# A change to a kernel

A Trainium2 kernel in raw Bass. Each change is traced through the code before it is run; then its result is given, and at the end why.

## The inputs

From the reference program:

~~~python
kernel_name = 'mk_sandwich_d1_jaxref_r4_d6cbc8'
~~~

The reference program's inputs, by name, type and shape:

~~~text
L0_attn_x: float32 [4, 1024, 256]
L0_attn_W_in: float32 [512, 256]
L0_attn_conv_w: float32 [256, 3]
L0_attn_W_x: float32 [96, 256]
L0_attn_W_dt: float32 [256, 64]
L0_attn_b_dt: float32 [256]
L0_attn_A_log: float32 [256, 16]
L0_attn_D_param: float32 [256]
L0_attn_W_C: float32 [256, 16]
L0_attn_W_out: float32 [256, 256]
L0_ffn_gate_w: float32 [8, 256]
L0_ffn_W1: float32 [8, 256, 1024]
L0_ffn_b1: float32 [8, 1024]
L0_ffn_W2: float32 [8, 1024, 256]
L0_ffn_b2: float32 [8, 256]
L0_ffn_sW1: float32 [256, 1024]
L0_ffn_sb1: float32 [1024]
L0_ffn_sW2: float32 [1024, 256]
L0_ffn_sb2: float32 [256]
~~~

## The kernel

This version passes the check below. Parts that the changes do not touch are left out, as marked.

~~~python
import concourse.bass as bass
from concourse import mybir
from contextlib import ExitStack
T, D, F, E, NB, TB = 4096, 256, 1024, 8, 4, 1024
NTOK = T // 128
ROWS = 256
NTILE = (2 * T + E * (ROWS - 1)) // ROWS
NCOL = NTILE * ROWS // 128
CI, CT, CO, CM8, CTH, CTI, CMH, CEP, CP, CR, CV = 0, 128, 256, 384, 392, 408, 448, 456, 457, 458, 586
CW = 650
class Queues:
    ENGINES = ("tensor", "vector", "scalar", "gpsimd", "sync")
    def __init__(self, sem):
        self.items = {e: [] for e in self.ENGINES}
        self.sems = {e: sem("s_" + e) for e in self.ENGINES}
        self.count = {e: 0 for e in self.ENGINES}
    def op(self, engine, fn, *after):
        self.count[engine] += 1
        self.items[engine].append((fn, after, self.sems[engine], 1))
        return (self.sems[engine], self.count[engine], engine)
    def dma(self, engine, lane, fn, *after):
        lane.count += 16
        self.items[engine].append((fn, after, lane.sem, 16))
        return (lane.sem, lane.count, lane.sem)
    def play(self, engine, eng):
        seen = {}
        for fn, after, sem, n in self.items[engine]:
            for s, value, key in after:
                if seen.get(key, 0) < value:
                    eng.wait_ge(s, value)
                    seen[key] = value
            fn(eng).then_inc(sem, n)
class Lane:
    def __init__(self, sem):
        self.sem, self.count = sem, 0
class Ring:
    def __init__(self, bufs):
        self.bufs, self.free, self.at = bufs, [() for _ in bufs], -1
        self.held = set()
    def take(self):
        assert len(self.held) < len(self.bufs)
        self.at = (self.at + 1) % len(self.bufs)
        while self.at in self.held:
            self.at = (self.at + 1) % len(self.bufs)
        self.held.add(self.at)
        return self.at, self.bufs[self.at], self.free[self.at]
    def give(self, i, *after):
        self.held.discard(i)
        self.free[i] = after
def build(nc, x, W_inT, conv_w, W_xT, W_dtT, b_dt, A_log, D_param, W_CT, W_outT, gate_wT,
          W1, b1, W2, b2, sW1, sb1, sW2, sb2, cst, sel, out):
    f32, bf16, i32, u32 = mybir.dt.float32, mybir.dt.bfloat16, mybir.dt.int32, mybir.dt.uint32
    ALU, ACT, AX = mybir.AluOpType, mybir.ActivationFunctionType, mybir.AxisListType
    x1_d = nc.dram_tensor("x1_d", [T, D], f32, kind="Internal").ap()
    xn_d = nc.dram_tensor("xn_d", [T, D], f32, kind="Internal").ap()
    sh_d = nc.dram_tensor("sh_d", [T, D], f32, kind="Internal").ap()
    z_d = nc.dram_tensor("z_d", [2 * T, D], f32, kind="Internal").ap()
    ctx = ExitStack()
    with ctx:
        def sb(name, shape, dt=f32):
            return ctx.enter_context(nc.sbuf_tensor(name, shape, dt))
        def sem(name):
            return ctx.enter_context(nc.semaphore(name))
        lanes = {}
        def lane(name):
            if name not in lanes:
                lanes[name] = Lane(sem("l_" + name))
            return lanes[name]
        q = Queues(sem)
        op, dma = q.op, q.dma
        C = sb("C", [128, CW])
        SEL = sb("SEL", [96, 16], bf16)
        ident, tri, ones = C[:, CI:CI + 128], C[:, CT:CT + 128], C[:, CO:CO + 128]
# ... lines 74 to 76 left out
        wxz = sb("wxz", [128, 2, 512])
        wx = sb("wx", [128, 2, 176])
        wdc = sb("wdc", [80, 256])
        wout = sb("wout", [128, 2, 256])
        wg = sb("wg", [128, 2, 8])
        cw = sb("cw", [128, 2, 3])
        bdt = sb("bdt", [128, 2])
        nea = sb("nea", [128, 2, 16])
        Dp = sb("Dp", [128, 2])
        s1 = sb("s1", [128, 2, F])
        s2 = sb("s2", [128, 8, D])
        sb1t = sb("sb1t", [128, 8])
        sb2t = sb("sb2t", [128, D])
# ... lines 90 to 94 left out
        stats = sb("stats", [128, 8, 6])
        mv = sb("mv", [128, 8, 2])
        rs = sb("rs", [128, 8])
        nm = sb("nm", [128, 8])
        ARENA = 45060
        arena = sb("arena", [128, ARENA])
        at = [0]
        def cut(n):
# ... lines 103 to 109 stand in the diff
            return a.rearrange("(j p) d -> p j d", p=128)
        nT = cut(2048).rearrange("p (c t) -> p c t", c=2)
# ... lines 112 to 118 stand in the diff
        xcp = TA.rearrange("p (c t) -> p c t", c=2)
# ... lines 120 to 141 stand in the diff
            for h in range(4):
                x_t[b, h] = dma("sync", lane(f"x{h}"), lambda e, h=h: e.dma_start(
                    xnb[:, 2 * h:2 * h + 2, :], rows8(x[b])[:, 2 * h:2 * h + 2, :]), *st["TA"])
        load_x(0)
        load(C[:, :], cst)
        load(cw[:, :, :], conv_w.rearrange("(c p) k -> p c k", p=128))
        t_c = load(wxz[:, :, :], W_inT.rearrange("(c p) e -> p c e", p=128))
        z_wx = op("gpsimd", lambda e: e.memset(wx[:, :, :], 0.0))
        wxv = W_xT.rearrange("(c p) e -> p c e", p=128)
        pieces = [(0, 0, 64), (64, 80, 16)] + [(80 + 32 * g, 64, 16) for g in range(3)]
        for to, fr, n in pieces:
            t_wx = dma("sync", lane("wx"), lambda e, to=to, fr=fr, n=n: e.dma_start(
                wx[:, :, to:to + n], wxv[:, :, fr:fr + n]), z_wx)
        load(wdc[0:64, :], W_dtT, "v")
        load(wdc[64:80, :], W_CT, "v")
        load(bdt[:, :], b_dt, "v")
        load(nea[:, :, :], A_log.rearrange("(c p) n -> p c n", p=128), "v")
        load(SEL[:, :], sel, "v")
        load(Dp[:, :], D_param, "v")
        load(wout[:, :, :], W_outT.rearrange("(c p) e -> p c e", p=128), "v")
        t_v = load(wg[:, :, :], gate_wT.rearrange("(c p) e -> p c e", p=128), "v")
        load(s1[:, :, :], sW1.rearrange("(c p) f -> p c f", p=128), "s")
# ... lines 164 to 186 stand in the diff
                for c in range(2):
                    i, ps, fr = gen.take()
                    for j in range(4):
                        t = op("tensor", lambda e, j=j, c=c, h=h, ps=ps: e.transpose(
# ... lines 191 to 235 stand in the diff
                    for k in range(2):
# ... lines 237 to 248 stand in the diff
                i, ps, fr = gen.take()
                for k in range(2):
                    t = op("tensor", lambda e, sl=sl, k=k, ps=ps: e.matmul(
                        ps[0:80, :], wx[:, k, 0:80], xs[p][:, k, sl],
                        start=k == 0, stop=k == 1), *txs, t_wx, *fr)
                t = op("scalar", lambda e, sl=sl, ps=ps: e.copy(
                    dcb[p][0:80, sl], ps[0:80, :]), t, *st.get(f"dc{p}", ()))
                tdc.append(t)
                gen.give(i, t)
                yield
            r["dc"] = tdc[1]
            v, m = [], []
            for h in range(2):
                sl = slice(512 * h, 512 * h + 512)
# ... lines 263 to 282 stand in the diff
                for k in range(2):
                    tm = op("tensor", lambda e, sl=sl, k=k, ps=ps: e.matmul(
                        ps[0:96, :], wx[:, k, 80:176], xs[p][:, k, sl],
                        start=k == 0, stop=k == 1), *fr)
                tm = op("scalar", lambda e, sl=sl, ps=ps: e.copy(btmp[0][:, sl], ps[0:96, :]), tm, *cv)
# ... lines 288 to 308 stand in the diff
            t1 = op("vector", lambda e: e.tensor_copy(bst[p][0:64, :], btmp[1][0:64, :]), t)
            t = op("vector", lambda e: e.tensor_tensor(
                btmp[0][0:32, :], btmp[1][0:32, :], bst[p][0:32, :], ALU.subtract), t1)
            r["bst"] = op("vector", lambda e: e.tensor_copy(bst[p][0:32, :], btmp[0][0:32, :]), t)
            st["TA"] = (r["bst"],)
            if b + 1 < NB:
# ... lines 315 to 403 stand in the diff
                    for k in range(2):
                        t = op("tensor", lambda e, g=g, j=j, k=k, ps=ps: e.matmul(
# ... lines 406 to 438 stand in the diff
                    t = op("tensor", lambda e, j=j, k=k, ps=ps: e.matmul(
                        ps[:, 8 * j:8 * j + 8], nT[:, k, 128 * j:128 * j + 128], wg[:, k, :],
                        start=k == 0, stop=k == 1), *xt[j // 4], *fr)
            t = op("scalar", lambda e, ps=ps: e.copy(
                lg[:, 8 * b:8 * b + 8, :], ps[:, 0:64].rearrange("p (j e) -> p j e", j=8)), t)
# ... lines 444 to 450 stand in the diff
                hw = []
                for f in range(0, 8, 2):
                    i, ps, fr = gen.take()
                    for a in range(2):
                        for k in range(2):
                            t = op("tensor", lambda e, f=f + a, a=a, k=k, g=g, ps=ps: e.matmul(
                                ps[:, 256 * a:256 * a + 256], s1[:, k, 128 * f:128 * f + 128],
                                nT[:, k, 256 * g:256 * g + 256], start=k == 0, stop=k == 1), t_s, *xt, *fr)
# ... lines 459 to 468 stand in the diff
                    for f in range(8):
# ... lines 470 to 476 stand in the diff
                for j in range(2):
                    t2 = op("vector", lambda e, j=j, ps=ps, O=O: e.tensor_tensor(
                        O[:, j, :], sb2t[:, :], ps[:, 256 * j:256 * j + 256], ALU.add), t, t_s, *fo)
                gen.give(i, t2)
                o = dma("sync", lane(f"sh{io}"), lambda e, g=g, O=O: e.dma_start(
# ... lines 482 to 517 stand in the diff
        at[0] = kept
        oh_at = at[0]
        OHp = cut(2 * 4096).rearrange("p (n m) -> p n m", m=128)
        OHq = cut(2 * 32 * NCOL).rearrange("p (n m) -> p n m", m=NCOL)
        rb = cut(256 * 12)
        at3 = [0]
        def r3(n=256):
            at3[0] += n
# ... lines 526 to 528 left out
        def over_e(a):
            return a.unsqueeze(2).to_broadcast([128, NTOK, 8])
        def over_j(a):
            return a.unsqueeze(1).to_broadcast([128, NTOK, 8])
        pr, oh1, oh2, eq, M, pre, tot, inc = (r3() for _ in range(8))
        mx, z, ix, m1, m2, cnt = (r3(32) for _ in range(6))
        nt, ts, te, bs = (r3(8) for _ in range(4))
        ntb = r3(128)
        te8 = cut(NTILE * 8)
        texf = cut(NTILE)
        posi, qi, pi = (cut(64).bitcast(i32) for _ in range(3))
        posf, qf, pf = cut(64), cut(64), cut(64)
# ... lines 541 to 564 left out
        for x8 in range(8):
            t2 = dve(lambda e, x8=x8: e.tensor_tensor_scan(
# ... lines 567 to 580 left out
        t2 = dve(lambda e: e.tensor_tensor(pre, pre, inc, ALU.add), t2)
        t2 = dve(lambda e: e.tensor_tensor(pre, pre, tot, ALU.subtract), t2)
# ... lines 583 to 593 left out
        for h in range(4):
            sl = slice(16 * h, 16 * h + 16)
# ... lines 596 to 603 left out
            for n in range(16 * h, 16 * h + 16):
                t2 = op("tensor", lambda e, n=n: e.matmul(
# ... lines 606 to 608 left out
        for _ in fill:
            pass
        t = dve(lambda e: e.tensor_scalar(vt, TAB, float(2 * T), None, ALU.add), t2)
        t_v2 = dve(lambda e: e.tensor_copy(ids[:, :], vt), t)
        t_idg = dve(lambda e: e.tensor_scalar(idg[:, :], ids[:, :], T - 1, None, ALU.bitwise_and), t_v2)
        t = dve(lambda e: e.tensor_tensor(z, m1, m2, ALU.add))
        t = dve(lambda e: e.reciprocal(z, z), t)
        dve(lambda e: e.tensor_tensor(wts[:, 0, :], m1, z, ALU.mult), t)
        t_w = dve(lambda e: e.tensor_tensor(wts[:, 1, :], m2, z, ALU.mult), t)
        w1v = W1.rearrange("e (c p) f -> e p c f", p=128)
        w2v = W2.rearrange("e (c p) h -> e p c h", p=128)
        NW = 2
        ringW = Ring([(cut(2048).rearrange("p (c f) -> p c f", c=2),
                       cut(2048).rearrange("p (c h) -> p c h", c=8), cut(8), cut(256)) for _ in range(NW)])
        ringG = Ring([cut(512).rearrange("p (j d) -> p j d", j=2) for _ in range(3)])
        ringX = Ring([cut(512).rearrange("p (c t) -> p c t", c=2) for _ in range(2)])
        ringH = Ring([cut(2048).rearrange("p (f t) -> p f t", f=8) for _ in range(2)])
        ringY = Ring([cut(512).rearrange("p (j d) -> p j d", j=2) for _ in range(3)])
        pX, pH, pY = Ring(PS[0:2]), Ring(PS[3:6]), Ring(PS[6:8])
        done = [(q.sems[e], q.count[e], e) for e in ("tensor", "scalar", "vector")]
        regs = {}
        def read(i):
            def fn(e):
# ... lines 632 to 638 stand in the diff
            iw, W, fw = ringW.take()
# ... lines 640 to 648 stand in the diff
                t = dma("gpsimd", lane(f"G{ig}"), lambda e, g=g, j=j: e.indirect_dma_start(
                    g[:, j, :], None, xn_d,
                    bass.IndirectOffsetOnAxis(ap=idg[:, 2 * i + j:2 * i + j + 1].bitcast(u32), axis=0)),
                    t_idg, *fg, *last)
            G[i] = (ig, g, t)
        def turn(i):
            ig, g, t_g = G[i]
            ix_, ps, fr = pX.take()
            for c in range(2):
                for j in range(2):
                    t = op("tensor", lambda e, c=c, j=j, ps=ps, g=g: e.transpose(
                        ps[:, 256 * c + 128 * j:256 * c + 128 * j + 128], g[:, j, 128 * c:128 * c + 128],
                        ident), t_g, *done, *fr)
# ... lines 662 to 668 stand in the diff
            weights(i)
        for i in range(3):
            gather(i)
        turn(0)
        scat = []
        for i in range(NTILE):
            iw, (w1, w2, bb1, bb2), t_wt = Ws[i]
            ixs, xT, t_x = XT[i]
            ih, h, fh = ringH.take()
            hw = []
            for f in range(0, 8, 2):
                ip, ps, fr = pH.take()
                for a in range(2):
                    for k in range(2):
                        t = op("tensor", lambda e, f=f + a, a=a, k=k, ps=ps, w1=w1, xT=xT: e.matmul(
                            ps[:, 256 * a:256 * a + 256], w1[:, k, 128 * f:128 * f + 128], xT[:, k, :],
                            start=k == 0, stop=k == 1), t_x, t_wt, *fr)
                for a in range(2):
                    t2 = op("scalar", lambda e, f=f + a, a=a, ps=ps, h=h, bb1=bb1: e.activation(
                        h[:, f, :], ps[:, 256 * a:256 * a + 256], ACT.Gelu, bias=bb1[:, f:f + 1]), t, t_wt, *fh)
                    hw.append(t2)
                pH.give(ip, t2)
# ... lines 691 to 693 left out
            ip, ps, fr = pY.take()
# ... lines 695 to 701 left out
            for j in range(2):
                t2 = op("vector", lambda e, j=j, ps=ps, y=y, bb2=bb2: e.tensor_tensor(
# ... lines 704 to 726 left out
        def load_l(b):
            il, (XX, S), fl = Lb[b]
            rows = slice(TB * b, TB * (b + 1))
            dma("sync", lane(f"L{il}"), lambda e, rows=rows, S=S: e.dma_start(
                S, rows8(sh_d[rows, :])), *done, *R[b]["sh"], *fl)
            Lb[b] += (dma("sync", lane(f"L{il}"), lambda e, rows=rows, XX=XX: e.dma_start(
                XX, rows8(x1_d[rows, :])), *R[b]["stored"], *fl),)
        for b in range(3):
            load_l(b)
        for b in range(NB):
            if b == 3:
                Lb[b] = ringL.take()
                load_l(b)
            il, (XX, S), fl, t_l = Lb[b]
            sw = []
            for g in range(4):
                iz, Z, fz = ringZ.take()
                for k in range(2):
                    r0 = T * k + TB * b + 256 * g
                    t_z = dma("scalar" if k else "sync", lane(f"Z{iz}"), lambda e, k=k, Z=Z, r0=r0: e.dma_start(
                        Z[k], rows8(z_d[r0:r0 + 256, :])), *scat, *last, *fz)
                for j in range(2 * g, 2 * g + 2):
                    n = 8 * b + j
                    for k in range(2):
                        t = dve(lambda e, j=j, n=n, k=k, S=S, Z=Z: e.scalar_tensor_tensor(
                            S[:, j, :], Z[k][:, j % 2, :], wts[:, k, n:n + 1], S[:, j, :], ALU.mult, ALU.add),
# ... lines 753 to 759 stand in the diff
                t = dve(lambda e, XX=XX, S=S, sl=sl: e.tensor_tensor(
                    XX[:, sl, :], XX[:, sl, :], S[:, sl, :], ALU.add), w[4 * h + 3], t_l)
                outs.append(dma("sync", lane(f"out{h}"), lambda e, b=b, XX=XX, sl=sl: e.dma_start(
                    rows8(out[b])[:, sl, :], XX[:, sl, :]), t))
            ringL.give(il, *outs)
        block = ctx.enter_context(nc.Block())
        @block.tensor
        def _(eng):
            q.play("tensor", eng)
        @block.vector
        def _(eng):
            q.play("vector", eng)
        @block.scalar
        def _(eng):
            q.play("scalar", eng)
        @block.gpsimd
        def _(eng):
            q.play("gpsimd", eng)
        @block.sync
        def _(eng):
            q.play("sync", eng)
            for ln in lanes.values():
                eng.wait_ge(ln.sem, ln.count)
def kernel(**inputs):
# ... lines 784 to 809 left out
    A, Fp = "L0_attn_", "L0_ffn_"
# ... lines 811 to 828 left out
~~~

## The check

Each version is built for the chip and then run in the instruction-level simulator with its race detector on. The run must end, and the outputs must be finite and agree with the reference within bounds. A version can fail by a data race, a semaphore race, a deadlock, NaN or inf, wrong values, a read of memory that it has not written, or a refusal by the build. The simulator fills memory that was never written with NaN and refuses most reads of bytes that still belong to an earlier tile. The race detector takes semaphore waits and drains, with what follows from them, as order. Queue order serves between TensorE's matmuls and transposes, except in the row-tile case below; on another engine it does not order a compute instruction's write after an earlier compute instruction's read, whatever the distance. It also counts as data races, when nothing orders them, two engines on one PSUM bank and 32-partition quadrant, reads included; two matmuls from different row tiles of one tiling mode into one bank and quadrant; and two Pool instructions in which different Q7 cores both read or both write the same 16 partitions, the cores being counted from each operand's start partition. A wait on an engine's compute instruction covers its earlier compute instructions. Most reads of SBUF or PSUM bytes last written under another tensor's name are refused, padding included.

## Change 1, to the kernel above

~~~diff
--- before.py
+++ after.py
@@ -103,7 +103,8 @@
             at[0] += n
             assert at[0] <= ARENA, at[0]
             return arena[:, at[0] - n:at[0]]
-        PS = [ctx.enter_context(nc.psum_tensor(f"ps{i}", [128, 512], f32)) for i in range(8)]
+        PSUM = ctx.enter_context(nc.psum_tensor("psum", [128, 8 * 512], f32))
+        PS = [PSUM[:, 512 * i:512 * i + 512] for i in range(8)]
         def load(dst, src, name="w"):
             return dma("sync", lane(name), lambda e: e.dma_start(dst, src))
         def rows8(a):
@@ -112,7 +113,7 @@
         hT = cut(2048).rearrange("p (f t) -> p f t", f=8)
         ringO = Ring([cut(512).rearrange("p (j d) -> p j d", j=2) for _ in range(2)])
         kept = at[0]
-        X = cut(2048).rearrange("p (j d) -> p j d", j=8)
+        ringX1 = Ring([cut(512).rearrange("p (j d) -> p j d", j=2) for _ in range(2)])
         TA = cut(2052)
         TBb = cut(2048)
         xnb = TA[:, 0:2048].rearrange("p (j d) -> p j d", j=8)
@@ -120,22 +121,23 @@
         btmp = [TA[0:96, 0:1024], TA[0:96, 1024:2048]]
         xnT = TBb.rearrange("p (c t) -> p c t", c=2)
         spt = xnT
-        dbl = [[cut(2048).rearrange("p (c t) -> p c t", c=2) for _ in range(2)] for _ in range(3)]
-        xs, dts, us = dbl
+        xs, dts = [[cut(2048).rearrange("p (c t) -> p c t", c=2) for _ in range(2)] for _ in range(2)]
+        us = cut(2048).rearrange("p (c t) -> p c t", c=2)
         zsl = [cut(2048).rearrange("p (j d) -> p j d", j=8) for _ in range(2)]
         dcb = [cut(1024) for _ in range(2)]
         bst = [cut(512).bitcast(bf16) for _ in range(2)]
-        ringA = Ring([cut(1024) for _ in range(2)])
+        ringA = Ring([cut(1024) for _ in range(4)])
         ringB = Ring([cut(1024) for _ in range(2)])
-        ringS = Ring([cut(1024) for _ in range(5)])
+        ringS = Ring([cut(1024) for _ in range(6)])
         PA, PB = cut(2048), cut(2048)
         yb = PA.rearrange("p (c t) -> p c t", c=2)
+        nb = PA.rearrange("p (j d) -> p j d", j=8)
         gb = PB.rearrange("p (j d) -> p j d", j=8)
         Cs = cut(1024)
         gen = Ring(PS[6:8])
-        bbr = Ring([PS[0:2], PS[2:4]])
-        ssum = PS[4:6]
-        st = {"ln": (), "TA": (), "TB": (), "PA": (), "PB": (), "hT": (), "Cs": (), "X": (), "nT": ()}
+        bbr = Ring([PSUM[:, 0:1024], PSUM[:, 1024:2048]])
+        ssum = PSUM[:, 2048:3072]
+        st = {"ln": (), "TA": (), "TB": (), "PA": (), "PB": (), "hT": (), "Cs": (), "nT": (), "u": [(), ()]}
         R = {}
         x_t = {}
         def load_x(b):
@@ -164,23 +166,27 @@
         load(s2[:, :, :], sW2.rearrange("(c p) h -> p c h", p=128), "s")
         load(sb1t[:, :], sb1, "s")
         t_s = load(sb2t[:, :], sb2.unsqueeze(0).to_broadcast([128, D]), "s")
+        def exp_ln():
+            return op("scalar", lambda e: e.preload_act_table_set("natural_log_exp_and_others"))
+        exp_ln()
         t_ea = op("scalar", lambda e: e.activation(nea[:, :, :], nea[:, :, :], ACT.Exp), t_v)
         t_nea = op("vector", lambda e: e.tensor_scalar(
             nea[:, :, :], nea[:, :, :], -1.0, None, ALU.mult), t_ea)
-        def layernorm(src, dst, *ready):
+        def layernorm(src, dst, w, *ready):
             for j in range(8):
                 t = op("vector", lambda e, j=j: e.bn_stats(stats[:, j, :], src(j)), *ready[j])
             for j in range(8):
                 t = op("vector", lambda e, j=j: e.bn_aggr(mv[:, j, :], stats[:, j, :]), t, *st["ln"])
             t = op("vector", lambda e: e.tensor_scalar(rs[:, :], mv[:, :, 1], eps, None, ALU.add), t)
             t = op("gpsimd", lambda e: e.tensor_tensor(rs[:, :], rs[:, :], mhalf, ALU.pow), t)
+            yield
             t = op("vector", lambda e: e.scalar_tensor_tensor(
                 nm[:, :], mv[:, :, 0], -1.0, rs[:, :], ALU.mult, ALU.mult), t)
-            w = [op("scalar", lambda e, j=j: e.activation(
-                dst(j), src(j), ACT.Identity, bias=nm[:, j:j + 1], scale=rs[:, j:j + 1]), t)
-                for j in range(8)]
+            for j in range(8):
+                w.append(op("scalar", lambda e, j=j: e.activation(
+                    dst(j), src(j), ACT.Identity, bias=nm[:, j:j + 1], scale=rs[:, j:j + 1]), t))
             st["ln"] = (w[-1],)
-            return w
+            yield
         def transposed(src, dst, after, free, w):
             for h in range(2):
                 w.append([])
@@ -191,45 +197,41 @@
                             ps[:, 128 * j:128 * j + 128], src(4 * h + j)[:, 128 * c:128 * c + 128],
                             ident), t_c, after[4 * h + j], *fr)
                     t = op("scalar", lambda e, c=c, h=h, ps=ps: e.copy(
-                        dst[:, c, 512 * h:512 * h + 512], ps[:, :]), t, *free)
+                        dst[:, c, 512 * h:512 * h + 512], ps), t, *free)
                     gen.give(i, t)
                     w[h].append(t)
                     yield
-        def prep(b):
-            p = b % 2
-            r = R[b] = {}
-            w = layernorm(lambda j: xnb[:, j, :], lambda j: xnb[:, j, :],
-                          *[(x_t[b, j // 2], t_c) for j in range(8)])
-            yield
-            xt = []
+        def prep_a(b):
+            r = R[b] = {"xt": [], "a": []}
+            w, xt, a = [], r["xt"], r["a"]
+            yield from layernorm(lambda j: xnb[:, j, :], lambda j: xnb[:, j, :], w,
+                                 *[(x_t[b, j // 2], t_c) for j in range(8)])
             yield from transposed(lambda j: xnb[:, j, :], xnT, w, st["TB"], xt)
-            a = [op("gpsimd", lambda e: e.memset(xcp[:, :, 0:1], 0.0), xt[1][1]),
-                 op("gpsimd", lambda e: e.memset(xcp[:, :, 1025:1026], 0.0), xt[1][1])]
-            cv, txs = [], []
+            a += [op("gpsimd", lambda e: e.memset(xcp[:, :, 0:1], 0.0), xt[1][1]),
+                  op("gpsimd", lambda e: e.memset(xcp[:, :, 1025:1026], 0.0), xt[1][1])]
             for c in range(2):
                 for h in range(2):
                     i, ps, fr = gen.take()
                     for k in range(2):
                         t = op("tensor", lambda e, c=c, h=h, k=k, ps=ps: e.matmul(
-                            ps[:, :], wxz[:, k, 128 * c:128 * c + 128],
+                            ps, wxz[:, k, 128 * c:128 * c + 128],
                             xnT[:, k, 512 * h:512 * h + 512], start=k == 0, stop=k == 1), *xt[h], *fr)
                     t = op("scalar", lambda e, c=c, h=h, ps=ps: e.copy(
-                        xcp[:, c, 1 + 512 * h:513 + 512 * h], ps[:, :]), t, xt[1][1])
+                        xcp[:, c, 1 + 512 * h:513 + 512 * h], ps), t, xt[1][1])
                     gen.give(i, t)
                     a.append(t)
                     yield
-                t = op("vector", lambda e, c=c: e.tensor_scalar(
+        def prep_b(b):
+            p, r = b % 2, R[b]
+            xt, a = r["xt"], r["a"]
+            cv, txs = [], []
+            def conv(c):
+                t = op("vector", lambda e: e.tensor_scalar(
                     xs[p][:, c, :], xcp[:, c, 1:1025], cw[:, c, 1:2], None, ALU.mult), *a, *st.get(f"xs{p}", ()))
-                t = op("vector", lambda e, c=c: e.scalar_tensor_tensor(
+                t = op("vector", lambda e: e.scalar_tensor_tensor(
                     xs[p][:, c, :], xcp[:, c, 0:1024], cw[:, c, 0:1], xs[p][:, c, :], ALU.mult, ALU.add), t)
-                t = op("vector", lambda e, c=c: e.scalar_tensor_tensor(
-                    xs[p][:, c, :], xcp[:, c, 2:1026], cw[:, c, 2:3], xs[p][:, c, :], ALU.mult, ALU.add), t)
-                cv.append(t)
-            yield
-            for c in range(2):
-                txs.append(op("scalar", lambda e, c=c: e.activation(
-                    xs[p][:, c, :], xs[p][:, c, :], ACT.Silu), cv[c]))
-            r["xs"] = txs[1]
+                cv.append(op("vector", lambda e: e.scalar_tensor_tensor(
+                    xs[p][:, c, :], xcp[:, c, 2:1026], cw[:, c, 2:3], xs[p][:, c, :], ALU.mult, ALU.add), t))
             for g in range(4):
                 i, ps, fr = gen.take()
                 for j in range(2):
@@ -237,12 +239,19 @@
                         t = op("tensor", lambda e, g=g, j=j, k=k, ps=ps: e.matmul(
                             ps[:, 256 * j:256 * j + 256], xnT[:, k, 128 * (2 * g + j):128 * (2 * g + j) + 128],
                             wxz[:, k, 256:512], start=k == 0, stop=k == 1), *xt[1], *fr)
-                z = op("scalar", lambda e, g=g, ps=ps: e.activation(
-                    zsl[p][:, 2 * g:2 * g + 2, :], ps[:, :], ACT.Silu), t, *st.get(f"zs{p}", ()))
+                z = op("scalar", lambda e, g=g, ps=ps: e.copy(
+                    zsl[p][:, 2 * g:2 * g + 2, :], ps), t, *st.get(f"zs{p}", ()))
                 gen.give(i, z)
+                if g % 2 == 0:
+                    conv(g // 2)
                 yield
-            r["zs"] = z
             st["TB"] = (t,)
+            for c in range(2):
+                txs.append(op("scalar", lambda e, c=c: e.activation(
+                    xs[p][:, c, :], xs[p][:, c, :], ACT.Silu), cv[c]))
+            r["xs"] = txs[1]
+            r["zs"] = op("scalar", lambda e: e.activation(zsl[p], zsl[p], ACT.Silu), z)
+            exp_ln()
             tdc, tb = [], []
             for h in range(2):
                 sl = slice(512 * h, 512 * h + 512)
@@ -263,20 +272,18 @@
                 for c in range(2):
                     i, ps, fr = gen.take()
                     t = op("tensor", lambda e, c=c, sl=sl, ps=ps: e.matmul(
-                        ps[:, :], wdc[0:64, 128 * c:128 * c + 128], dcb[p][0:64, sl],
+                        ps, wdc[0:64, 128 * c:128 * c + 128], dcb[p][0:64, sl],
                         start=True, stop=True), tdc[h], t_v, *fr)
                     u = op("scalar", lambda e, c=c, sl=sl, ps=ps: e.activation(
-                        dts[p][:, c, sl], ps[:, :], ACT.Relu, bias=bdt[:, c:c + 1]),
+                        dts[p][:, c, sl], ps, ACT.Relu, bias=bdt[:, c:c + 1]),
                         t, *st.get(f"dt{p}", ()))
-                    a = op("scalar", lambda e, c=c, sl=sl, ps=ps: e.activation(
-                        spt[:, c, sl], ps[:, :], ACT.Abs, bias=bdt[:, c:c + 1]), t, *st["TB"])
-                    gen.give(i, u, a)
-                    v.append(a)
+                    t = op("scalar", lambda e, c=c, sl=sl, ps=ps: e.activation(
+                        spt[:, c, sl], ps, ACT.Abs, bias=bdt[:, c:c + 1]), t, *st["TB"])
+                    gen.give(i, u, t)
+                    v.append(t)
                     m.append(u)
                 yield
-            for c in range(2):
-                t = op("scalar", lambda e, c=c: e.activation(
-                    spt[:, c, :], spt[:, c, :], ACT.Exp, scale=-1.0), *v)
+            t = op("scalar", lambda e: e.activation(spt, spt, ACT.Exp, scale=-1.0), *v)
             for h in range(2):
                 sl = slice(512 * h, 512 * h + 512)
                 i, ps, fr = gen.take()
@@ -288,21 +295,11 @@
                 gen.give(i, tm)
                 tb.append(tm)
                 yield
-            lnw = []
-            for c in range(2):
-                lnw.append(op("scalar", lambda e, c=c: e.activation(
-                    spt[:, c, :], spt[:, c, :], ACT.Ln, bias=1.0), t))
-            td = []
-            for c in range(2):
-                td.append(op("vector", lambda e, c=c: e.scalar_tensor_tensor(
-                    dts[p][:, c, :], spt[:, c, :], 1e-5, dts[p][:, c, :], ALU.add, ALU.add), lnw[c], *m))
-            r["dt"] = td[1]
-            st["TB"] = (td[1],)
-            ue = "vector" if b == 0 else "gpsimd"
-            for c in range(2):
-                t = op(ue, lambda e, c=c: e.tensor_tensor(
-                    us[p][:, c, :], dts[p][:, c, :], xs[p][:, c, :], ALU.mult), td[c], r["xs"], *st.get(f"u{p}", ()))
-            r["u"] = t
+            t = op("scalar", lambda e: e.activation(spt, spt, ACT.Ln, bias=1.0), t)
+            yield
+            r["dt"] = op("vector", lambda e: e.scalar_tensor_tensor(
+                dts[p], spt, 1e-5, dts[p], ALU.add, ALU.add), t, *m)
+            st["TB"] = (r["dt"],)
             yield
             t = op("vector", lambda e: e.tensor_copy(bst[p][0:96, :], btmp[0]), *tb, *st.get(f"bst{p}", ()))
             t = op("vector", lambda e: e.tensor_tensor(btmp[1], btmp[0], bst[p][0:96, :], ALU.subtract), t)
@@ -315,89 +312,108 @@
                 load_x(b + 1)
             yield
         GROUP = 4
+        def scaled(b, c, engine):
+            r, p = R[b], b % 2
+            r["u", c] = op(engine, lambda e: e.tensor_tensor(
+                us[:, c, :], dts[p][:, c, :], xs[p][:, c, :], ALU.mult), r["dt"], r["xs"], *st["u"][c])
+        Y = []
+        def yout():
+            b, c, t_sum, t_cs = Y.pop()
+            p, r = b % 2, R[b]
+            t = op("vector", lambda e: e.tensor_tensor(yb[:, c, :], Cs, ssum, ALU.mult), t_sum, t_cs, *st["PA"])
+            st["ssum"] = st["Cs"] = (t,)
+            t = op("vector", lambda e: e.scalar_tensor_tensor(
+                yb[:, c, :], xs[p][:, c, :], Dp[:, c:c + 1], yb[:, c, :], ALU.mult, ALU.add), t, r["xs"])
+            if c == 1:
+                r["y"] = t
+                st[f"xs{p}"] = (t, r["u", 0], r["u", 1])
+        AHEAD, LAG = 3, 2
         def main(b):
             p, r = b % 2, R[b]
-            nxt = {}
+            bb_of, a_of, due = {}, {}, []
             def spread(k):
                 i, bb, fr = bbr.take()
+                n = k % 16
                 for h in range(2):
-                    n = k % 16
-                    t = op("tensor", lambda e, h=h, bb=bb, n=n: e.matmul(
-                        bb[h][:, :], SEL[:, n:n + 1].to_broadcast([96, 128]),
+                    t = op("tensor", lambda e, h=h: e.matmul(
+                        bb[:, 512 * h:512 * h + 512], SEL[:, n:n + 1].to_broadcast([96, 128]),
                         bst[p][0:96, 512 * h:512 * h + 512], start=True, stop=True), r["bst"], t_v, *fr)
-                nxt[k] = (i, bb, t)
+                bb_of[k] = (i, bb, t)
+                st[f"bst{p}"] = (t,)
+            def decay(k):
+                i, A, fr = ringA.take()
+                c, n = k // 16, k % 16
+                t = op("scalar", lambda e: e.activation(
+                    A, dts[p][:, c, :], ACT.Exp, scale=nea[:, c, n:n + 1]), r["dt"], t_nea, *fr)
+                a_of[k] = (i, A, t)
+                st[f"dt{p}"] = (t, r["u", 0], r["u", 1]) if k == 31 else ()
+            def add(S, n, i, t):
+                for h in range(2):
+                    t2 = op("tensor", lambda e, h=h: e.matmul(
+                        ssum[:, 512 * h:512 * h + 512], ident, S[:, 512 * h:512 * h + 512],
+                        start=n == GROUP - 1, stop=n == 15), t, *st.get("ssum", ()))
+                ringS.give(i, t2)
+                return t2
             spread(0)
-            wait = []
-            for c in range(2):
-                free = st.get("ssum", ())
-                def add(S, n, is_, t):
+            for k in range(AHEAD):
+                decay(k)
+            for k in range(32):
+                c, n = k // 16, k % 16
+                if k == 6:
+                    scaled(b, 1, "gpsimd")
+                if k + AHEAD < 32:
+                    decay(k + AHEAD)
+                if k < 31:
+                    spread(k + 1)
+                i, bb, t_b = bb_of[k]
+                ib, Bx, fb = ringB.take()
+                t = op("vector", lambda e, bb=bb, Bx=Bx, c=c: e.tensor_tensor(
+                    Bx, us[:, c, :], bb, ALU.mult), t_b, r["u", c], *fb)
+                bbr.give(i, t)
+                st["u"][c] = (t,)
+                i_s, S, fs = ringS.take()
+                ia, A, t_a = a_of[k]
+                t_sc = op("vector", lambda e, A=A, Bx=Bx, S=S: e.tensor_tensor_scan(
+                    S, A, Bx, 0.0, ALU.mult, ALU.add), t_a, t, *fs)
+                ringA.give(ia, t_sc)
+                ringB.give(ib, t_sc)
+                if n == 4 and Y:
+                    yout()
+                if due and due[0][0] <= k:
+                    t_sum = add(*due.pop(0)[1])
+                    if not due and n == LAG - 1:
+                        Y.append((b, c - 1, t_sum, t_cs))
+                if n % GROUP == 0:
+                    S0, i0, t_p = S, i_s, t_sc
+                else:
+                    t_p = op("gpsimd", lambda e, S=S, S0=S0: e.tensor_tensor(S0, S0, S, ALU.add), t_p, t_sc)
+                    ringS.give(i_s, t_p)
+                if n % GROUP == GROUP - 1:
+                    due.append((k + LAG, (S0, n, i0, t_p)))
+                if n == 6:
                     for h in range(2):
-                        t2 = op("tensor", lambda e, h=h: e.matmul(
-                            ssum[h][:, :], ident, S[:, 512 * h:512 * h + 512],
-                            start=n == GROUP - 1, stop=n == 15), t, *free)
-                    ringS.give(is_, t2)
-                    return t2
-                for n in range(16):
-                    k = 16 * c + n
-                    if k < 31:
-                        spread(k + 1)
-                    ia, A, fa = ringA.take()
-                    t_a = op("scalar", lambda e, A=A, c=c, n=n: e.activation(
-                        A, dts[p][:, c, :], ACT.Exp, scale=nea[:, c, n:n + 1]), r["dt"], t_nea, *fa)
-                    i, bb, t_b = nxt[k]
-                    ib, Bx, fb = ringB.take()
-                    for h in range(2):
-                        t = op("vector", lambda e, h=h, bb=bb, Bx=Bx, c=c: e.tensor_tensor(
-                            Bx[:, 512 * h:512 * h + 512], us[p][:, c, 512 * h:512 * h + 512],
-                            bb[h][:, :], ALU.mult), t_b, r["u"], *fb)
-                    bbr.give(i, t)
-                    is_, S, fs = ringS.take()
-                    t_sc = op("vector", lambda e, A=A, Bx=Bx, S=S: e.tensor_tensor_scan(
-                        S, A, Bx, 0.0, ALU.mult, ALU.add), t_a, t, *fs)
-                    ringA.give(ia, t_sc)
-                    ringB.give(ib, t_sc)
-                    if wait:
-                        t_sum = add(*wait.pop())
-                    if n % GROUP == 0:
-                        S0, i0, t_p = S, is_, t_sc
-                    else:
-                        t_p = op("gpsimd", lambda e, S=S, S0=S0: e.tensor_tensor(S0, S0, S, ALU.add), t_p, t_sc)
-                        ringS.give(is_, t_p)
-                    if n % GROUP == GROUP - 1:
-                        wait.append((S0, n, i0, t_p))
-                    if n == 4:
-                        for h in range(2):
-                            i2, ps, fr = gen.take()
-                            sl = slice(512 * h, 512 * h + 512)
-                            t = op("tensor", lambda e, c=c, sl=sl, ps=ps: e.matmul(
-                                ps[:, :], wdc[64:80, 128 * c:128 * c + 128], dcb[p][64:80, sl],
-                                start=True, stop=True), r["dc"], *fr)
-                            t_cs = op("scalar", lambda e, sl=sl, ps=ps: e.copy(
-                                Cs[:, sl], ps[:, :]), t, *st["Cs"])
-                            gen.give(i2, t_cs)
-                            st[f"dc{p}"] = (t,)
-                    if n < 15:
-                        yield
-                t_sum = add(*wait.pop())
-                for h in range(2):
-                    sl = slice(512 * h, 512 * h + 512)
-                    t = op("vector", lambda e, sl=sl, c=c, h=h: e.tensor_tensor(
-                        yb[:, c, sl], Cs[:, sl], ssum[h][:, :], ALU.mult), t_sum, t_cs, *st["PA"])
-                st["ssum"] = (t,)
-                st["Cs"] = (t,)
-                t = op("vector", lambda e, c=c: e.scalar_tensor_tensor(
-                    yb[:, c, :], xs[p][:, c, :], Dp[:, c:c + 1], yb[:, c, :], ALU.mult, ALU.add), t, r["xs"])
-                if c == 1:
-                    r["y"] = t
-                    st[f"xs{p}"] = (t, r["u"])
-                    st[f"dt{p}"] = (t_a, r["u"])
-                    st[f"u{p}"] = (t_sc,)
-                    st[f"bst{p}"] = (t_b,)
+                        i2, ps, fr = gen.take()
+                        sl = slice(512 * h, 512 * h + 512)
+                        t = op("tensor", lambda e, c=c, sl=sl, ps=ps: e.matmul(
+                            ps, wdc[64:80, 128 * c:128 * c + 128], dcb[p][64:80, sl],
+                            start=True, stop=True), r["dc"], *fr)
+                        t_cs = op("scalar", lambda e, sl=sl, ps=ps: e.copy(Cs[:, sl], ps), t, *st["Cs"])
+                        gen.give(i2, t_cs)
+                        st[f"dc{p}"] = (t,)
                 yield
+            while due:
+                t_sum = add(*due.pop(0)[1])
+            Y.append((b, 1, t_sum, t_cs))
         def post(b):
             p, r = b % 2, R[b]
-            t_x = dma("sync", lane("X"), lambda e: e.dma_start(X, rows8(x[b])), *st["X"])
             gt = []
+            def gated(g, i, ps, t):
+                t = op("vector", lambda e: e.tensor_tensor(
+                    gb[:, 2 * g:2 * g + 2, :], zsl[p][:, 2 * g:2 * g + 2, :],
+                    ps.rearrange("p (j d) -> p j d", j=2), ALU.mult), t, r["zs"], *st["PB"])
+                gen.give(i, t)
+                gt.extend([t, t])
+            held = None
             for g in range(4):
                 i, ps, fr = gen.take()
                 for j in range(2):
@@ -406,33 +422,37 @@
                             ps[:, 256 * j:256 * j + 256], yb[:, k, 128 * (2 * g + j):128 * (2 * g + j) + 128],
                             wout[:, k, :], start=k == 0, stop=k == 1), r["y"], *fr)
                 st["PA"] = (t,)
-                t = op("vector", lambda e, g=g, ps=ps: e.tensor_tensor(
-                    gb[:, 2 * g:2 * g + 2, :], zsl[p][:, 2 * g:2 * g + 2, :],
-                    ps[:, :].rearrange("p (j d) -> p j d", j=2), ALU.mult), t, r["zs"], *st["PB"])
-                gen.give(i, t)
-                gt += [t, t]
+                if held:
+                    gated(*held)
+                held = (g, i, ps, t)
                 yield
-            st[f"zs{p}"] = (t,)
-            w = layernorm(lambda j: gb[:, j, :], lambda j: gb[:, j, :], *[(t,) for t in gt])
-            yield
+            gated(*held)
+            st[f"zs{p}"] = (gt[-1],)
+            w = []
+            yield from layernorm(lambda j: gb[:, j, :], lambda j: gb[:, j, :], w, *[(t,) for t in gt])
             ta = []
             for h in range(4):
                 sl = slice(2 * h, 2 * h + 2)
-                ta.append(op("gpsimd", lambda e, sl=sl: e.tensor_tensor(
-                    X[:, sl, :], X[:, sl, :], gb[:, sl, :], ALU.add), w[2 * h + 1], t_x))
+                ix, X1, fx = ringX1.take()
+                t_x = dma("sync", lane(f"X{ix}"), lambda e, X1=X1, sl=sl: e.dma_start(
+                    X1, rows8(x[b])[:, sl, :]), *fx)
+                ta.append(op("gpsimd", lambda e, sl=sl, X1=X1: e.tensor_tensor(
+                    gb[:, sl, :], X1, gb[:, sl, :], ALU.add), w[2 * h + 1], t_x))
+                ringX1.give(ix, ta[-1])
             o1 = dma("sync", lane("x1"), lambda e: e.dma_start(
-                rows8(x1_d[TB * b:TB * (b + 1), :]), X), ta[3])
+                rows8(x1_d[TB * b:TB * (b + 1), :]), gb), ta[3])
             yield
-            w = layernorm(lambda j: X[:, j, :], lambda j: gb[:, j, :], *[(ta[j // 2],) for j in range(8)])
+            w = []
+            yield from layernorm(lambda j: gb[:, j, :], lambda j: nb[:, j, :], w,
+                                 *[(ta[j // 2], *st["PA"]) for j in range(8)])
+            st["PB"] = (o1, w[7])
             o2 = dma("sync", lane("xn"), lambda e: e.dma_start(
-                rows8(xn_d[TB * b:TB * (b + 1), :]), gb), w[7])
+                rows8(xn_d[TB * b:TB * (b + 1), :]), nb), w[7])
             r["stored"] = (o1, o2)
-            st["X"] = (o1, w[7])
-            yield
             xt = []
-            yield from transposed(lambda j: gb[:, j, :], nT, w, st["nT"], xt)
+            yield from transposed(lambda j: nb[:, j, :], nT, w, st["nT"], xt)
             r["nT"] = xt
-            st["PB"] = (o2, xt[1][1])
+            st["PA"] = (o2, xt[1][1])
             i, ps, fr = gen.take()
             for j in range(8):
                 for k in range(2):
@@ -444,7 +464,7 @@
             gen.give(i, t)
             r["lg"] = t
             yield
-        def shared(b):
+        def shared(b, direct=False):
             r = R[b]
             for g in range(4):
                 xt = r["nT"][g // 2]
@@ -459,10 +479,14 @@
                     st["nT"] = (t,)
                     for a in range(2):
                         t = op("scalar", lambda e, f=f + a, a=a, ps=ps: e.activation(
-                            hT[:, f, :], ps[:, 256 * a:256 * a + 256], ACT.Gelu, bias=sb1t[:, f:f + 1]),
-                            t, *st["hT"])
+                            hT[:, f, :], ps[:, 256 * a:256 * a + 256], ACT.Gelu if direct else ACT.Identity,
+                            bias=sb1t[:, f:f + 1]), t, *st["hT"])
                         hw.append(t)
                     gen.give(i, t)
+                    yield
+                if not direct:
+                    hw = [op("scalar", lambda e: e.activation(hT, hT, ACT.Gelu), t)] * 8
+                    exp_ln()
                     yield
                 i, ps, fr = gen.take()
                 for j in range(2):
@@ -470,7 +494,7 @@
                         t = op("tensor", lambda e, j=j, f=f, ps=ps: e.matmul(
                             ps[:, 256 * j:256 * j + 256], hT[:, f, 128 * j:128 * j + 128], s2[:, f, :],
                             start=f == 0, stop=f == 7), hw[f], *fr)
-                        if (f, j) in ((3, 0), (7, 0), (3, 1)):
+                        if f % 4 == 3:
                             yield
                 st["hT"] = (t,)
                 io, O, fo = ringO.take()
@@ -482,36 +506,50 @@
                     rows8(sh_d[TB * b + 256 * g:TB * b + 256 * g + 256, :]), O), t2)
                 ringO.give(io, o)
                 r.setdefault("sh", []).append(o)
-                yield
         def chain(*gens):
             for g in gens:
                 yield from g
-        def weave(front, steps, side, total):
+        def part(side, n):
+            for _ in range(n):
+                next(side, None)
+        NA, NBB, NPOST, NSH = 10, 12, 15, 36
+        YAT = 5
+        for _ in chain(prep_a(0), prep_b(0)):
+            pass
+        scaled(0, 0, "vector")
+        for b in range(NB):
+            early = prep_a(b + 1) if b + 1 < NB else iter(())
+            late, total = [], 0
+            if b:
+                late.append(post(b - 1))
+                total += NPOST
+            if b + 1 < NB:
+                late.append(prep_b(b + 1))
+                total += NBB
+            if b:
+                late.append(shared(b - 1))
+                total += NSH
+            late = chain(*late)
             done = 0
-            for s, _ in enumerate(front):
-                while done * steps < total * (s + 1):
-                    done += 1
-                    next(side, None)
-            for _ in side:
-                pass
-        NPREP, NPOST, NSH = 22, 12, 32
-        for _ in prep(0):
-            pass
-        for b in range(NB):
-            side, total = [], 0
-            if b:
-                side += [post(b - 1), shared(b - 1)]
-                total += NPOST + NSH
+            for k, _ in enumerate(main(b)):
+                if k < YAT:
+                    part(early, NA // YAT)
+                    continue
+                if k == YAT:
+                    part(early, 99)
+                want = -(-total * (k + 1 - YAT) // (32 - YAT))
+                part(late, want - done)
+                done = want
+            part(late, 99)
             if b + 1 < NB:
-                side.append(prep(b + 1))
-                total += NPREP
-            weave(main(b), 32, chain(*side), total)
+                scaled(b + 1, 0, "vector")
+        yout()
         for _ in post(NB - 1):
             pass
         last = [(q.sems[e], q.count[e], e) for e in q.ENGINES if q.count[e]]
         for b in range(NB):
             last += list(R[b]["stored"])
-        fill = shared(NB - 1)
+        fill = shared(NB - 1, direct=True)
         def filler(n):
             for _ in range(n):
                 next(fill, None)
@@ -632,7 +670,7 @@
                 regs[i] = e.value_load(texp[0:1, i:i + 1], min_val=0, max_val=E - 1)
                 return e.dma_start(Ws[i][1][0], w1v[bass.ds(regs[i], 1)].squeeze(0))
             return fn
-        def part(i, n, src):
+        def piece(i, n, src):
             return lambda e: e.dma_start(Ws[i][1][n], src(regs[i]))
         Ws, G, XT = {}, {}, {}
         def weights(i):
@@ -640,9 +678,9 @@
             Ws[i] = (iw, W)
             ln = lane(f"W{iw}")
             dma("sync", ln, read(i), t_ex, *fw, *last)
-            dma("sync", ln, part(i, 1, lambda v: w2v[bass.ds(v, 1)].squeeze(0)))
-            dma("sync", ln, part(i, 2, lambda v: b1[bass.ds(v, 1)].squeeze(0)))
-            Ws[i] += (dma("sync", ln, part(i, 3, lambda v: b2[bass.ds(v, 1)].to_broadcast([128, D]))),)
+            dma("sync", ln, piece(i, 1, lambda v: w2v[bass.ds(v, 1)].squeeze(0)))
+            dma("sync", ln, piece(i, 2, lambda v: b1[bass.ds(v, 1)].squeeze(0)))
+            Ws[i] += (dma("sync", ln, piece(i, 3, lambda v: b2[bass.ds(v, 1)].to_broadcast([128, D]))),)
         def gather(i):
             ig, g, fg = ringG.take()
             for j in range(2):
@@ -662,7 +700,7 @@
             ringG.give(ig, t)
             ixs, xT, fx = ringX.take()
             t_x = op("vector", lambda e, ps=ps, xT=xT: e.tensor_copy(
-                xT, ps[:, :].rearrange("p (c t) -> p c t", c=2)), t, *fx)
+                xT, ps.rearrange("p (c t) -> p c t", c=2)), t, *fx)
             pX.give(ix_, t_x)
             XT[i] = (ixs, xT, t_x)
         for i in range(min(NW, NTILE)):
@@ -753,7 +791,9 @@
                             t_z, t_l, t_w, *([t] if k else []))
                     sw.append((t,))
                 ringZ.give(iz, t)
-            w = layernorm(lambda j, S=S: S[:, j, :], lambda j, S=S: S[:, j, :], *sw)
+            w = []
+            for _ in layernorm(lambda j, S=S: S[:, j, :], lambda j, S=S: S[:, j, :], w, *sw):
+                pass
             outs = []
             for h in range(2):
                 sl = slice(4 * h, 4 * h + 4)
~~~

### Trace

1. Hunks in diff order.
   - PSUM becomes one tensor, with `PS` as 512-column slices.
   - `X` becomes `ringX1` (2×512). `us` is single. `ringA` goes to 4 and `ringS` to 6. `nb` aliases `PA`. `bbr` and `ssum` are 1024-wide.
   - `exp_ln` is added, and `layernorm` becomes a generator filling `w`.
   - `prep` splits into `prep_a` and `prep_b`, with one-shot Silu, Exp, Ln and dt.
   - `scaled`, `yout` and `main` get AHEAD 3 and LAG 2.
   - `post` holds one PSUM slot late, uses lanes `X0`/`X1`, adds x1 into `gb`, and writes xn to `nb`.
   - `shared` does Identity, then one Gelu. The weave is new.
   - In the tail, `part` is renamed `piece` and the layernorm loop is drained.

2. Space, in fp32 columns. Kept: 2048+2048+1024 = 5120. Then ringX1 1024, TA 2052, TBb 2048, xs/dts 8192, us 2048, zsl 4096, dcb 2048, bst 1024, ringA 4096, ringB 2048, ringS 6144, PA/PB 4096, Cs 1024 make 39940. The sum is 45060, exactly `ARENA`. The PSUM tensor is 8×2 KiB per partition, the full 16 KiB.

3. Operand legality. Each matmul still targets one 512-column slice. `Bx = us*bb` and `Cs*ssum` on VectorE read 1024 columns over two banks with one PSUM input each; the Trainium skill ("Advanced Engine Details and Errata") allows an instruction to read several banks. The new Pool work (`scaled(b,1)`, the `gb` add) is SBUF only and starts at partition 0.

4. Can a wait name a later instruction? Every `after` tuple comes from an op already appended, and `Ring.take` returns only given slots. Append order is therefore a topological order, and no cycle exists. What remains is ring assertions.
   - ringA: `decay(0..2)` holds 3 and `decay(3)` makes 4 of 4; k=0 gives one. At k=15, slots for 15–17 are held and `decay(18)` fills the fourth. After k=28 no more are taken.
   - ringS: at k=5 the slots for S0 of group 0, S0 of group 1 and the current one are held, 3 of 6.
   - bbr: k and k+1 are held, 2 of 2.
   - gen: `post` carries one held slot over a yield, and `shared` one. `main` at n=6 takes and gives one at a time, so 2 at most.

5. `us` single buffer. `scaled(b+1,0)` is emitted after all of `main(b)` and waits `st["u"][0]`, the vector read at k=15. `scaled(b,1,"gpsimd")` at k=6 waits the read at k=31 of the previous block. k=16 waits `r["u", 1]`. For b=0 nothing came earlier. The order holds.

6. `dts`. `st[f"dt{p}"]` is `()` for k<31: could `prep_b` see it empty? `prep_b(b+1)` uses the other parity, last set by `decay(31)` of `main(b-1)` to (Exp, u0, u1), which covers the scalar, vector and Pool readers. The conditional evaluates `r["u", 1]` only at k=31, called in trip 28, after trip 6.

7. `ssum`, `Cs` and `Y`. In main(0), Y is empty at k=4. The group of k=3 is added at 5. The n=15 group is added at 17, where n=1=LAG-1 and `due` is empty, so Y gets (0,0). `yout` at 20 reads `ssum` and `Cs`. The next start matmul, at 21, waits `st["ssum"]`; the next `Cs` copy, at 22, waits `st["Cs"]`. The last group drains after k=31 and `yout` follows at k=4 of the next block, before the add at 5 and the copy at 6. The final `yout()` takes (3,1). Banks 4–5 are never touched by two engines at once.

8. PA is now both `yb` and `nb`. Is `post(b-1)` finished with `nb` when `yout` at k=20 writes `yb`? Late steps emitted through k=19: ceil(63·15/27)=35 for b=1,2, and ceil(51·15/27)=29 for b=3. `post` has 14 yields, so `st["PA"]=(o2, xt[1][1])` is already set, and `yout` waits it. In the other direction, bn_stats of the second layernorm waits `*st["PA"]`, the last wout matmul. The `nb` write follows it through bn_aggr, pow and nm. `post` starts after k=5, and `r["y"]` is set at k=4.

9. PB. `gated` waits `st["PB"]=(o1, w[7])`: the x1 store, and the scalar reads that themselves follow bn_stats. The Pool add waits `w[2h+1]` and `t_x`; o1 waits `ta[3]`. Slot 0 of X1 is refilled at h=2 after `ta[0]`, which waited for that slot's first load. These are separate lanes, each with one load in flight.

10. Lane `x1` is also load_x's lane for h=1. Could a wait be met by the wrong increment? Counts: ld0 16, ld1 32, ld2 48, o1(0) 64, ld3 80, o1(1) 96, o1(2) 112, o1(3) 128. o1(0) issues after `ta[3]`, which descends from vector work behind prep_a(2)'s wait for 48. The vector wait for 80 needs both o1(0) and ld3 in full. The wait for 64 in `post(1)` is skipped by `seen`. The wait for 96 in `post(2)` comes before o1(2) can issue. Each total is needed whole.

11. TA and TB. Transposes read `xnb`; xcp writes wait `xt[1][1]`. `conv` waits all of `a`, and btmp copies wait `*cv`, which is filled at g=0 and g=2. In the g loop, `conv` has its own `t`, so `st["TB"]=(t,)` stays the last xnT matmul, and Abs waits it. The next xnT write waits `r["dt"]`. Exp waits `*v`, Ln waits `t`, and the later loop assigns only `tm`.

12. xs and zsl. Conv of block b+1 waits `st[f"xs{p}"]`, set by `yout` at k=4, before `prep_b` starts. The zsl copy waits `gt[-1]` of `post(b-1)`, chained ahead of `prep_b`. The joint Silu waits the last copy `z`, and a wait on it covers the earlier three.

13. Layernorm buffers. Only one layernorm is open at a time: `prep_a` is drained at k=5 before late work. Before the tail, new bn_stats follow the old bn_aggr through x_t behind bst, through `gated`, or through `ta`. `mv`, `rs` and `nm` are protected by `st["ln"]`, assigned before the last yield. `w` is complete when used.

14. Shared. Identity writes to hT wait `st["hT"]`. The whole Gelu waits the last Identity, and matmuls wait the Gelu through `hw`. bias+Identity then Gelu gives the same value. The direct form keeps per-slice waits. `exp_ln` touches no tensor; the Trainium skill ("ScalarE: Activation LUTs") says the named set holds exp and ln, and that the back end places loads before activations needing them. It does not describe this builder call.

15. Tail. `last` is taken after `post(3)` and holds every engine count and all x1 and xn stores, so arena reuse follows the ringX1 and `nb` users. The renamed `piece` avoids nothing live. Unprinted tail lines that use `PS` cannot be judged.

16. Weighing: no fault is found. The riskiest new access is `yout` at k=20 writing `yb` over `nb`, closed by `*st["PA"]` holding `(o2, xt[1][1])`. The unseen builder call `preload_act_table_set` is a smaller risk. The forecast is that the check will be passed.

Verdict before the run: it passes the check (chance of passing: 83 in 100).

### Result

The version failed with a semaphore race.

~~~text
SemaphoreRace: PE (I-110) waits for semaphore $102 s_scalar >= 23, which can be met by Activation (I-5575) (incremented it to 21), Activation (I-5577) (incremented it to 22), Activation (I-5579) (incremented it to 23) and also by Activation (I-5575) (incremented it to 21), Activation (I-5577) (incremented it to 22), Activation (I-5584) (incremented it to 26): on hardware the wait may pass after either.
~~~

## Trying a fix

The message says that PE's wait for `s_scalar >= 23` can pass with I-5584, the increment to 26, standing in for I-5579. Scalar calls in append order: the first `exp_ln()` 1, `nea` Exp 2, layernorm 3 to 10, transposed copies 11 to 14, `xcp` copies 15 to 18, `zsl` copies 19 to 22, `xs` Silus 23 and 24, `zsl` Silu 25, second `exp_ln()` 26. PE waits for 23 through `*txs` in the `dcb` matmuls. So the table preload's increment is not held behind the activations before it, yet `exp_ln` counts it through `op`. No data depends on the preload. A repair can keep its increment off `s_scalar` or order it. Dropping it in `exp_ln` and `play` mends all three call sites, `shared` included, without a stall or a second semaphore.

~~~diff
--- before.py
+++ after.py
@@ -30,5 +30,7 @@
                     eng.wait_ge(s, value)
                     seen[key] = value
-            fn(eng).then_inc(sem, n)
+            ins = fn(eng)
+            if sem is not None:
+                ins.then_inc(sem, n)
 class Lane:
     def __init__(self, sem):
@@ -168,5 +170,6 @@
         t_s = load(sb2t[:, :], sb2.unsqueeze(0).to_broadcast([128, D]), "s")
         def exp_ln():
-            return op("scalar", lambda e: e.preload_act_table_set("natural_log_exp_and_others"))
+            q.items["scalar"].append((
+                lambda e: e.preload_act_table_set("natural_log_exp_and_others"), (), None, 0))
         exp_ln()
         t_ea = op("scalar", lambda e: e.activation(nea[:, :, :], nea[:, :, :], ACT.Exp), t_v)
~~~

With the preload uncounted, every increment of `s_scalar` comes from an activation or copy, and the message shows none of those as out of order. Later counts fall by one per preload, and the tuples follow because `op` assigns them. Nothing uses the return value of `exp_ln`. The risks are a builder that objects to a preload without an increment, and a second fault in the new weave that the early race at 23 hid. Both look smaller than the chance of a pass. Chance of passing: 80 in 100.

The patched version passed the check.

The pass confirms that the race lay in the preload's counted increment; the patched version was not run on a chip. The patch cures the fault: it adds no wait, gives up no overlap and keeps all three `exp_ln()` calls. No run tested the one in `shared` alone. The `dcb` matmuls that wait on `*txs` are those of `wx[:, k, 0:80], xs[p][:, k, sl]`, whose result `e.copy` puts into `dcb`.

## Why change 1 failed

Where every increment is 1, as on `s_scalar`, a wait for at least a count that the waiting engine does not already know reached is safe from an uncounted increment only if that increment is ordered after the wait or after the counted ones. The message shows the preload's increment ordered after neither. Before the change, no printed line put a preload among the increments of `s_scalar`.

Chip harm is unclear: the Trainium skill ("ScalarE: Activation LUTs") calls the table load a real ACT-engine instruction, and "PSUM — Partial Sum Buffer" calls ScalarE's queue strict FIFO.

The trace in hindsight. Step 14 stopped short at "`exp_ln` touches no tensor". That checked data and table contents, but not the increment that `op` attaches, nor whether it comes in order with the activations'. Step 16 ranked the call only as "a smaller risk", and its "no fault is found" and its forecast were wrong.

The printed code showed the preload passed to `op` with an empty `after`, and `play` giving each item its `.then_inc(sem, n)`. The second call stands right behind the Silu operations on which PE waits by bare count.

Step 14's "matmuls wait the Gelu through `hw`" rests on a count of the same semaphore, and an `exp_ln()` stands right behind that Gelu, so it needed the preload's increment to be ordered too. Step 12's wait on `z` is not exposed in this way: the joint Silu makes it on the scalar engine itself, in front of the second preload. Step 4 excluded deadlock and ring assertions; no step tested `s_scalar` for other increments that could meet a wait. The space sum of 45060 and the step counts 35 and 29 hold on recount.

To carry over. When a change adds an instruction, such as a table preload, to an engine whose semaphore is waited on by running count, check whether it increments that semaphore. If it does, and the increments are equal, each wait that does not count its increment, and whose count the waiting engine does not already know reached, needs that increment ordered after the wait, or after the increments that the wait counts.
